# A change to a kernel

A Trainium2 kernel in Tile. Each change is traced through the code before it is run; then its result is given, and at the end why.

## The kernel

This version passes the check below.

~~~python
from contextlib import ExitStack
import numpy as np
import concourse.bass as bass
import concourse.tile as tile
from concourse import mybir
from concourse.masks import make_identity
from concourse._compat import with_exitstack
F32 = mybir.dt.float32
F32R = mybir.dt.float32r
U8 = mybir.dt.uint8
AF = mybir.ActivationFunctionType
ALU = mybir.AluOpType
AX = mybir.AxisListType
PSUM = bass.MemoryType.PSUM
P = 128
FMAX = float(np.finfo(np.float32).max)
@with_exitstack
def decoder_layer(
    ctx: ExitStack,
    tc: tile.TileContext,
    x: bass.AP,
    cx: bass.AP,
    qw: bass.AP,
    qs: bass.AP,
    kw: bass.AP,
    ks: bass.AP,
    vw: bass.AP,
    vs: bass.AP,
    ow: bass.AP,
    os_: bass.AP,
    wqd: bass.AP,
    wqk: bass.AP,
    wkvd: bass.AP,
    wvu: bass.AP,
    u1: bass.AP,
    v1: bass.AP,
    u2: bass.AP,
    v2: bass.AP,
    b1: bass.AP,
    b2: bass.AP,
    out: bass.AP,
):
    nc = tc.nc
    B, S, E = x.shape
    NT = B * S // P
    TB = S // P
    EC = E // P
    H, KVH, HD = 32, 8, 32
    KVD = KVH * HD
    XH, XD = 16, 64
    R = u1.shape[1]
    RC = R // P
    INTER = u2.shape[0]
    NF = (INTER + P - 1) // P
    FULL = INTER // P
    LAST = INTER - FULL * P
    xf = x.rearrange("b (t p) e -> (b t) p e", p=P)
    cf = cx.rearrange("b (t p) e -> (b t) p e", p=P)
    of = out.rearrange("b (t p) e -> (b t) p e", p=P)
    const = ctx.enter_context(tc.tile_pool(name="const", bufs=1, side="left"))
    stat = ctx.enter_context(tc.tile_pool(name="stat", bufs=1, side="left"))
    small = ctx.enter_context(tc.tile_pool(name="small", bufs=4, side="left"))
    dram = ctx.enter_context(tc.tile_pool(name="dram", bufs=1, space=bass.MemoryType.DRAM))
    wt = ctx.enter_context(tc.tile_pool(name="weights", bufs=1, side="right"))
    psA = ctx.enter_context(tc.tile_pool(name="psA", bufs=2, space=PSUM))
    psB = ctx.enter_context(tc.tile_pool(name="psB", bufs=1, space=PSUM))
    pss = ctx.enter_context(tc.tile_pool(name="pss", bufs=4, space=PSUM))
    pso = ctx.enter_context(tc.tile_pool(name="pso", bufs=1, space=PSUM))
    xin = ctx.enter_context(tc.tile_pool(name="x_in", bufs=4, side="left"))
    wk_ = ctx.enter_context(tc.tile_pool(name="work", bufs=1, side="left"))
    ident = const.tile([P, P], F32, name="ident")
    make_identity(nc, ident)
    ones = const.tile([P, P], F32, name="ones")
    nc.gpsimd.memset(ones, 1.0)
    mhalf = const.tile([P, TB], F32, name="mhalf")
    nc.gpsimd.memset(mhalf, -0.5)
    sel = const.tile([8, TB, P], F32, name="sel")
    nc.gpsimd.memset(sel, 1.0)
    for t in range(TB):
        nc.gpsimd.affine_select(
            sel[:, t, :], sel[:, t, :], [[1, P]], ALU.is_ge, 0.0,
            base=4 * t * 32, channel_multiplier=-32,
        )
        nc.gpsimd.affine_select(
            sel[:, t, :], sel[:, t, :], [[-1, P]], ALU.is_ge, 0.0,
            base=31 - 4 * t * 32, channel_multiplier=32,
        )
    x1 = dram.tile([NT, P, E], F32, name="x1")
    x2 = dram.tile([NT, P, E], F32, name="x2")
    dve, act = nc.vector.tensor_copy, nc.scalar.copy
    turn = [0]
    def bank(shape, name):
        turn[0] += 1
        if turn[0] % 3 == 1:
            return psB.tile(shape, F32, tag="psB", name=name)
        return psA.tile(shape, F32, tag="psA", name=name)
    def moments(mv, j, xs):
        st = small.tile([P, 2, 6], F32, tag="st", name="st")
        for h in range(2):
            nc.vector.bn_stats(st[:, h, :], xs[:, h * 512 : (h + 1) * 512])
        nc.vector.bn_aggr(mv[:, j, :], st.rearrange("p a b -> p (a b)"))
    def inv_std(rs, mv):
        nc.gpsimd.tensor_scalar_add(rs, mv[:, :, 1], 1e-5)
        nc.gpsimd.tensor_tensor(rs, rs, mhalf[:, : rs.shape[1]], ALU.pow)
    idle, credit = [], [0.0]
    def need(st):
        while not st.ready:
            idle.pop(0)()
    def statistics(st, mv, rs, tiles, first=False):
        st.ready = False
        def piece(j, h):
            if h == 0:
                st.six = small.tile([P, 2, 6], F32, tag="st", name="st")
            nc.vector.bn_stats(st.six[:, h, :], tiles[j][:, h * 512 : (h + 1) * 512])
            if h == 1:
                nc.vector.bn_aggr(mv[:, j, :], st.six.rearrange("p a b -> p (a b)"))
                if j == TB - 1:
                    inv_std(rs, mv)
                    st.ready = True
        pieces = [lambda j=j, h=h: piece(j, h) for j in range(TB) for h in range(2)]
        idle[:] = pieces + idle if first else idle + pieces
    mv2 = [stat.tile([P, TB, 2], F32, name=f"mv2_{b}") for b in range(B)]
    rs2 = [stat.tile([P, TB], F32, name=f"rs2_{b}") for b in range(B)]
    mv3 = [stat.tile([P, TB, 2], F32, name=f"mv3_{b}") for b in range(B)]
    rs3 = [stat.tile([P, TB], F32, name=f"rs3_{b}") for b in range(B)]
    def normed_half(x_, mv, rs, h):
        xn = wk_.tile([P, 512], F32, tag="xn", name="xn", bufs=2)
        nc.vector.tensor_scalar(
            xn, x_[:, h * 512 : (h + 1) * 512], mv, rs, ALU.subtract, ALU.mult
        )
        return xn
    def four_T(src, name):
        ps = bank([P, 4, P], name)
        for k in range(4):
            nc.tensor.transpose(ps[:, k, :], src[:, k * P : (k + 1) * P], ident)
        return ps
    class State:
        pass
    later, ripe = [], []
    def settle():
        now = list(ripe)
        ripe[:] = later
        later.clear()
        for f in now:
            f()
    class Part:
        def __init__(self, us, main, ahead=None):
            self.us, self.main, self.todo = us, main, ahead
        def ahead(self):
            if self.todo is not None:
                self.todo()
                self.todo = None
    queue = []
    def run_part():
        settle()
        p = queue.pop(0)
        p.ahead()
        if queue:
            queue[0].ahead()
        p.main()
        credit[0] += p.us
        while idle and credit[0] > 1.7:
            credit[0] -= 1.7
            idle.pop(0)()
        if not idle:
            credit[0] = 0.0
    qT_w = [wt.tile([P, EC, P], F32R, tag=f"qw{c}", name=f"qT_w{c}") for c in range(EC)]
    kT_w = wt.tile([P, EC, KVD], F32R, tag="kw", name="kT_w")
    vT_w = wt.tile([P, EC, KVD], F32R, tag="vw", name="vT_w")
    oT_w = wt.tile([P, EC, E], F32R, tag="ow", name="oT_w")
    v_sc = wt.tile([P, KVD], F32, tag="v_sc", name="v_sc")
    o_sc = wt.tile([P, E], F32, tag="o_sc", name="o_sc")
    def load_x(b):
        out = []
        for t in range(TB):
            xs = xin.tile([P, E], F32, tag="xin", name="xs")
            nc.sync.dma_start(xs, xf[b * TB + t])
            out.append(xs)
        return out
    xb, xr = {}, {}
    prow = wk_.tile([20, P], F32, tag="z", name="prow", bufs=2)
    for gh in range(2):
        nc.sync.dma_start(
            prow[gh * 4 : (gh + 1) * 4, :].rearrange("r (j d) -> r j d", d=HD),
            qs[gh * 512 : (gh + 1) * 512].rearrange("(j r d) -> r j d", j=4, r=4),
        )
    nc.sync.dma_start(prow[8:10, :], ks.rearrange("(c p) -> c p", p=P))
    nc.sync.dma_start(prow[10:12, :], vs.rearrange("(c p) -> c p", p=P))
    nc.sync.dma_start(prow[12:20, :], os_.rearrange("(c p) -> c p", p=P))
    pcol = wt.tile([P, 20], F32, name="pcol")
    ps = bank([P, 20], "ps_p")
    nc.tensor.transpose(ps, prow, ident[:20, :20])
    nc.vector.tensor_copy(pcol, ps)
    scol = wt.tile([P, 20], F32, name="scol")
    blocks = []
    def block(put, t, col, w, q=False, o=False):
        a = State()
        a.put, a.t, a.col, a.rows, a.q, a.o = put, t, col, w, q, o
        blocks.append(a)
    def columns(dst, t):
        return lambda e0: dst[:, e0 : e0 + 4, t * P : (t + 1) * P]
    for t in range(2):
        block(columns(kT_w, t), t, 8 + t, kw)
    for c in range(2):
        block(columns(qT_w[c], 0), c, c, qw, q=True)
    for t in range(2):
        block(columns(vT_w, t), t, 10 + t, vw)
    for c in range(2, EC):
        block(columns(qT_w[c], 0), c, c, qw, q=True)
    for t in range(EC):
        block(columns(oT_w, t), t, 12 + t, ow, o=True)
    room = ["oh1a", "oh1b", "ol1a", "ol1b", "oh0b", "ol0b", "oh0a", "ol0a"]
    where = room + room[:6] + room[:4] + room[:2]
    after = {}
    for i in range(len(room), len(where)):
        last = max(k for k in range(i) if where[k] == where[i])
        after.setdefault(last, []).append(i)
    def weight_load(i):
        a = blocks[i]
        a.w = wk_.tile([P, E], F32, tag=where[i], name="w")
        if a.q:
            gh, r = a.t // 4, a.t % 4
            for j in range(4):
                r0 = ((gh * 4 + j) * 4 + r) * HD
                nc.sync.dma_start(a.w[j * HD : (j + 1) * HD, :], a.rows[r0 : r0 + HD, :])
        elif a.o:
            rows = a.rows[a.t * P : (a.t + 1) * P, :]
            for c in range(EC):
                nc.sync.dma_start(
                    a.w[:, c * P : (c + 1) * P].rearrange("p (j d) -> p j d", d=HD),
                    rows.rearrange("p (g j r d) -> p g r j d", g=2, j=4, r=4)[:, c // 4, c % 4],
                )
        else:
            nc.sync.dma_start(a.w, a.rows[a.t * P : (a.t + 1) * P, :])
    def weight_sum(i):
        a = blocks[i]
        total = small.tile([P, 1], F32, tag="rs", name="total")
        nc.vector.tensor_reduce(total, a.w, AX.X, ALU.add, apply_absolute_value=True)
        s = small.tile([P, 1], F32, tag="s", name="s")
        nc.vector.tensor_scalar(s, total, 1.0 / E, 1e-8, ALU.mult, ALU.max)
        nc.gpsimd.tensor_scalar_mul(total, total, 0.0)
        nc.gpsimd.tensor_add(s, s, total)
        nc.gpsimd.tensor_mul(scol[:, a.col : a.col + 1], s, pcol[:, a.col : a.col + 1])
    def weight_turn(i):
        a = blocks[i]
        for h in range(2):
            nc.scalar.activation(
                a.put(4 * h), four_T(a.w[:, h * 512 : (h + 1) * 512], "ps_w"), AF.Sign
            )
    def weight_next(i):
        weight_turn(i)
        weight_sum(i)
        for k in after.get(i, []):
            weight_load(k)
    def scale_part(col0, n, dst):
        box = {}
        def ahead():
            box["dg"] = wk_.tile([P, n, P], F32, tag="xn", name="dg", bufs=2)
            for k in range(n):
                nc.gpsimd.tensor_scalar_mul(
                    box["dg"][:, k, :], ident, scol[:, col0 + k : col0 + k + 1]
                )
        def main():
            ps = bank([P, n, P], "ps_d")
            for k in range(n):
                nc.tensor.matmul(ps[:, k, :], ones, box["dg"][:, k, :], start=True, stop=True)
            nc.vector.tensor_copy(dst, ps.rearrange("p k c -> p (k c)"))
        return Part(0.3 * n, main, ahead)
    def weight(i):
        return Part(1.1, lambda: weight_next(i))
    def split(hi, lo, src):
        nc.scalar.copy(hi, src)
        nc.vector.tensor_sub(lo, src, hi)
    def nan_to_num(dst, y, shape, then):
        fin = wk_.tile(shape, U8, tag="fin", name="fin", bufs=2)
        tmp = wk_.tile(shape, F32, tag="z", name="tmp", bufs=2)
        nc.vector.tensor_scalar(dst, y, 0.0, 1e6, ALU.max, ALU.min)
        nc.gpsimd.tensor_scalar(tmp, y, 0.0, -1e6, ALU.min, ALU.max)
        nc.gpsimd.tensor_add(dst, dst, tmp)
        nc.vector.tensor_scalar(fin, y, 0.0, 0.0, ALU.mult, ALU.is_equal)
        def finish():
            nc.vector.copy_predicated(dst, fin, y)
            if then is not None:
                then()
        later.append(finish)
    def ln_parts(st, b):
        def ahead(q):
            t, h = q // 2, q % 2
            need(st)
            st.xn = getattr(st, "xn", {})
            st.xn[q] = normed_half(xb[b][t], st.mv[:, t, 0:1], st.rs[:, t : t + 1], h)
        def main(q):
            t, h = q // 2, q % 2
            if q == 0:
                st.xh = wk_.tile([P, EC, S], F32R, tag="xh", name="xh")
                st.xl = wk_.tile([P, EC, S], F32R, tag="xl", name="xl")
            ps = four_T(st.xn.pop(q), "ps_t")
            e4, t4 = slice(h * 4, (h + 1) * 4), slice(t * P, (t + 1) * P)
            split(st.xh[:, e4, t4], st.xl[:, e4, t4], ps)
        return [Part(0.5, lambda q=q: main(q), lambda q=q: ahead(q)) for q in range(2 * TB)]
    def ln_moments(st, b):
        st.mv = small.tile([P, TB, 2], F32, tag="mv1", name="mv1")
        st.rs = small.tile([P, TB], F32, tag="rs1", name="rs1")
        statistics(st, st.mv, st.rs, xb[b], first=True)
    def proj_T(st, w, col0, dst, then=None):
        box = {}
        def main(i):
            if i == 0:
                box["ps"] = bank([P, 2, S], "ps_q")
                box["y"] = wk_.tile([P, 2, S], F32, tag="y", name="y", bufs=2)
            ps, y = box["ps"], box["y"]
            for e in range(EC):
                for x_ in (st.xh, st.xl):
                    nc.tensor.matmul(
                        ps[:, i, :],
                        w(i, e),
                        x_[:, e, :],
                        start=(e == 0 and x_ is st.xh),
                        stop=(e == EC - 1 and x_ is st.xl),
                    )
            if i == 1:
                for k in range(2):
                    nc.scalar.activation(
                        y[:, k, :], ps[:, k, :], AF.Copy,
                        scale=scol[:, col0 + k : col0 + k + 1],
                    )
                nan_to_num(dst(), y, [P, 2, S], then)
        return [Part(2.0, lambda i=i: main(i)) for i in range(2)]
    def first_chunk(st, w, col, dst, scale=None):
        ps = bank([P, S], "ps_q1")
        for e in range(EC):
            for x_ in (st.xh, st.xl):
                nc.tensor.matmul(
                    ps, w(e), x_[:, e, :],
                    start=(e == 0 and x_ is st.xh),
                    stop=(e == EC - 1 and x_ is st.xl),
                )
        y = wk_.tile([P, S], F32, tag="y", name="y1", bufs=2)
        nc.scalar.activation(y, ps, AF.Copy, scale=scol[:, col : col + 1])
        fin = wk_.tile([P, S], U8, tag="fin", name="fin", bufs=2)
        tmp = wk_.tile([P, S], F32, tag="z", name="tmp", bufs=2)
        nc.vector.tensor_scalar(dst, y, 0.0, 1e6, ALU.max, ALU.min)
        nc.vector.tensor_scalar(tmp, y, 0.0, -1e6, ALU.min, ALU.max)
        nc.vector.tensor_scalar(fin, y, 0.0, 0.0, ALU.mult, ALU.is_equal)
        nc.vector.tensor_add(dst, dst, tmp)
        nc.vector.copy_predicated(dst, fin, y)
        if scale is not None:
            nc.vector.tensor_scalar_mul(dst, dst, scale)
    def q_parts(st, c0):
        return proj_T(
            st, lambda i, e: qT_w[c0 + i][:, e, :], c0, lambda: st.qT[:, c0 : c0 + 2, :]
        )
    K_SCALE = float(1.0 / np.sqrt(np.float32(HD)))
    def k_parts(st):
        def dst():
            st.kT = wk_.tile([P, 2, S], F32, tag="kT", name="kT", bufs=2)
            st.qT = wk_.tile([P, EC, S], F32, tag="qT", name="qT", bufs=2)
            return st.kT
        def then():
            nc.vector.tensor_scalar_mul(st.kT, st.kT, K_SCALE)
        return proj_T(st, lambda i, e: kT_w[:, e, i * P : (i + 1) * P], 8, dst, then)
    def v_parts(st):
        box = {}
        def main(t):
            if t == 0:
                box["ps"] = bank([P, TB, KVD], "ps_v")
                box["y"] = wk_.tile([P, TB, KVD], F32, tag="y", name="y", bufs=2)
            ps, y = box["ps"], box["y"]
            for e in range(EC):
                for x_ in (st.xh, st.xl):
                    nc.tensor.matmul(
                        ps[:, t, :],
                        x_[:, e, t * P : (t + 1) * P],
                        vT_w[:, e, :],
                        start=(e == 0 and x_ is st.xh),
                        stop=(e == EC - 1 and x_ is st.xl),
                    )
            if t == TB - 1:
                for k in range(TB):
                    nc.vector.tensor_mul(y[:, k, :], ps[:, k, :], v_sc)
                st.v = wk_.tile([P, TB, KVD], F32, tag="v", name="v", bufs=2)
                nan_to_num(st.v, y, [P, TB, KVD], None)
        return [Part(2.0, lambda t=t: main(t)) for t in range(TB)]
    def o_parts(st, t, h):
        b = st.b
        g = b * TB + t
        box = {}
        def main(half):
            if half == 0:
                box["ps"] = bank([P, 512], "ps_o")
            ps = box["ps"]
            for c in range(half * EC // 2, (half + 1) * EC // 2):
                for o_ in (st.oh, st.ol):
                    nc.tensor.matmul(
                        ps,
                        o_[c // 4][:, c % 4, t * P : (t + 1) * P],
                        oT_w[:, c, h * 512 : (h + 1) * 512],
                        start=(c == 0 and o_ is st.oh),
                        stop=(c == EC - 1 and o_ is st.ol),
                    )
            if half:
                y = wk_.tile([P, 512], F32, tag="y", name="y", bufs=2)
                nc.vector.tensor_mul(y, ps, o_sc[:, h * 512 : (h + 1) * 512])
                z = wk_.tile([P, 512], F32, tag="z", name="z", bufs=2)
                def then():
                    xs = xr[b][t][:, h * 512 : (h + 1) * 512]
                    nc.gpsimd.tensor_add(xs, xs, z)
                    if h == 1:
                        later.append(leave)
                def leave():
                    nc.gpsimd.dma_start(x1[g], xr[b][t])
                    if t == TB - 1:
                        statistics(xts[b], mv2[b], rs2[b], xr[b])
                nan_to_num(z, y, [P, 512], then)
        return [Part(2.0, lambda i=i: main(i)) for i in range(2)]
    def turned(p):
        ps = bank([P, TB, S], "ps_pt")
        for k in range(TB):
            for t in range(TB):
                nc.tensor.transpose(
                    ps[:, k, t * P : (t + 1) * P], p[:, t, k * P : (k + 1) * P], ident
                )
        pT = wk_.tile([P, TB, S], F32, tag="pT", name="pT", bufs=4)
        nc.scalar.copy(pT, ps)
        return pT
    class Self:
        def __init__(self, st, c):
            self.st, self.c = st, c
        def scores(self):
            st, c = self.st, self.c
            s = [pss.tile([P, TB, S], F32, tag="pss", name="s") for _ in range(4)]
            for t in range(TB):
                for j in range(4):
                    p0 = 32 * j
                    nc.tensor.matmul(
                        s[j][:, t, :],
                        st.qT[p0 : p0 + 32, c, t * P : (t + 1) * P],
                        st.kT[p0 : p0 + 32, c // 4, :],
                        start=True,
                        stop=True,
                    )
            return s
        def sums(self):
            self.po = pso.tile([P, 2, S], F32, tag="pso", name="po")
            nc.tensor.transpose(self.po[:8, 1, :P], self.sm.rearrange("p t j -> p (t j)"), ident)
            self.rT = wk_.tile([8, P], F32, tag="rT", name="rT")
            nc.vector.tensor_copy(self.rT, self.po[:8, 1, :P])
        def weighted(self, pTs):
            for k in range(TB):
                for j in range(4):
                    g, p0 = 4 * (self.c // 4) + j, 32 * j
                    nc.tensor.matmul(
                        self.po[p0 : p0 + 32, 0, :],
                        self.st.v[:, k, g * HD : (g + 1) * HD],
                        pTs[j][:, k, :],
                        start=(k == 0),
                        stop=(k == TB - 1),
                    )
        def early(self):
            for t in range(TB):
                nc.tensor.matmul(
                    self.po[:, 1, t * P : (t + 1) * P], sel[:, t, :], self.rT,
                    start=True, stop=True,
                )
            self.rb = wk_.tile([P, S], F32, tag="rb", name="rb")
            nc.scalar.copy(self.rb, self.po[:, 1, :])
        def late(self):
            st, c = self.st, self.c
            if c == 0:
                i = st.b % 2
                st.oh, st.ol = [
                    [wk_.tile([P, 4, S], F32R, tag=f"{n}{i}{h}", name=n) for h in "ab"]
                    for n in ("oh", "ol")
                ]
            nc.vector.tensor_mul(self.rb, self.po[:, 0, :], self.rb)
            split(st.oh[c // 4][:, c % 4, :], st.ol[c // 4][:, c % 4, :], self.rb)
    class Cross:
        def __init__(self, st, c):
            self.st, self.c = st, c
        def scores(self):
            st, c = self.st, self.c
            s = [pss.tile([P, TB, S], F32, tag="pss", name="s") for _ in range(4)]
            for i in range(2):
                for t in range(TB):
                    for j in range(2):
                        p0 = XD * j
                        nc.tensor.matmul(
                            s[2 * i + j][:, t, :],
                            st.cqk[p0 : p0 + XD, 2 * c + i, t * P : (t + 1) * P],
                            st.ckv[p0 : p0 + XD, :],
                            start=True,
                            stop=True,
                        )
            return s
        def sums(self):
            pass
        def weighted(self, pTs):
            self.po = pso.tile([P, 2, S], F32, tag="pso", name="po")
            for i in range(2):
                for k in range(TB):
                    for j in range(2):
                        nc.tensor.matmul(
                            self.po[XD * j : XD * (j + 1), i, :],
                            self.st.ckvT[:, k, :],
                            pTs[2 * i + j][:, k, :],
                            start=(k == 0),
                            stop=(k == TB - 1),
                        )
        def early(self):
            self.ol = wk_.tile([P, 2, S], F32, tag=("oh0a", "oh0b")[self.c % 2], name="ol")
            nc.vector.tensor_copy(self.ol, self.po)
        def late(self):
            ps = bank([P, TB, 4 * XD], "ps_o")
            for t in range(TB):
                for i in range(2):
                    nc.tensor.matmul(
                        ps[:, t, i * P : (i + 1) * P],
                        self.ol[:, i, t * P : (t + 1) * P],
                        xw.wvu[:, 2 * self.c + i, :],
                        start=True,
                        stop=True,
                    )
            y = wk_.tile([P, TB, 4 * XD], F32, tag="y", name="y", bufs=2)
            nc.vector.tensor_mul(
                y.rearrange("p t (h d) -> p (t h) d", h=4),
                ps.rearrange("p t (h d) -> p (t h) d", h=4),
                self.sm.rearrange("p t h -> p (t h)").unsqueeze(2).to_broadcast([P, 4 * TB, XD]),
            )
            for t in range(TB):
                xs = self.st.x[t][:, self.c * 4 * XD : (self.c + 1) * 4 * XD]
                nc.gpsimd.tensor_add(xs, xs, y[:, t, :])
    def step(cur, prev, parts, extra=None):
        s = cur.scores()
        nm = small.tile([P, 4, TB], F32, tag="nm", name="nm")
        cur.sm = small.tile([P, TB, 4], F32, tag="sm", name="sm")
        due = prev.prev if prev is not None else None
        if due is not None:
            due.early()
        pTs = []
        for j in range(4):
            nc.vector.tensor_reduce(nm[:, j, :], s[j], AX.X, ALU.max, negate=True)
            if prev is not None:
                pTs.append(turned(prev.p[j]))
        for p in queue[: min(parts, 2)]:
            p.ahead()
        if due is not None:
            due.late()
        cur.p, cur.prev = [], prev
        exps = []
        def exp(j, t):
            if t == 0:
                cur.p.append(wk_.tile([P, TB, S], F32, tag="p", name="p", bufs=4))
            nc.scalar.activation(
                cur.p[j][:, t, :], s[j][:, t, :], AF.Exp,
                bias=nm[:, j, t : t + 1], accum_out=cur.sm[:, t, j : j + 1],
            )
        exps = [(j, t) for j in range(4) for t in range(TB)]
        pe, sc = 0.0, 1.0
        for k in range(parts):
            pe += queue[0].us
            while exps and sc < pe:
                exp(*exps.pop(0))
                sc += 0.49
            run_part()
            if k == 0 and prev is not None:
                prev.sums()
            if k == 0 and extra is not None:
                extra()
        for e in exps:
            exp(*e)
        if not parts:
            if prev is not None:
                prev.sums()
            if extra is not None:
                extra()
        nc.vector.reciprocal(cur.sm, cur.sm)
        if prev is not None:
            prev.weighted(pTs)
            prev.prev = None
        return cur
    xw = State()
    xs_of = {}
    def cross_weights():
        w = wt.tile([P, 2, E], F32, tag="kw", name="w_down")
        xw.wqd = w[:, 0, :].rearrange("p (e l) -> p e l", e=EC)
        xw.wkvd = w[:, 1, :].rearrange("p (e a l) -> p e a l", e=EC, a=2)
        w = wt.tile([P, 2, E], F32, tag="vw", name="w_up")
        xw.wqk = w[:, 0, :]
        xw.wvu = w[:, 1, :].rearrange("p (i c) -> p i c", i=EC)
        nc.gpsimd.memset(w[:, 1, :], 0.0)
        nc.sync.dma_start(xw.wqd, wqd.rearrange("(e p) l -> p e l", p=P))
        nc.sync.dma_start(xw.wqk, wqk)
        for i in range(2):
            nc.sync.dma_start(xw.wkvd[:, :, i, :], wkvd.rearrange("(e p) l -> p e l", p=P))
        for j in range(2):
            nc.sync.dma_start(
                xw.wvu[XD * j : XD * (j + 1), :, XD * j : XD * (j + 1)],
                wvu.rearrange("l (i j d) -> l i j d", j=2, d=XD)[:, :, j, :],
            )
    def cross_x(st):
        st.x = []
        if st.b >= 3:
            need(fbs[(st.b - 3) // 2].half[(st.b - 3) % 2])
        for t in range(TB):
            xs = wt.tile([P, E], F32, tag=f"qw{2 * (st.b % 3) + t}", name="x1t")
            nc.sync.dma_start(xs, x1[st.b * TB + t])
            st.x.append(xs)
    def cross_c(st):
        st.c = []
        for t in range(TB):
            c = wt.tile([P, E], F32, tag=f"qw{6 + t}", name="c")
            nc.sync.dma_start(c, cf[st.b * TB + t])
            st.c.append(c)
    def ctx_parts(st, copies):
        def main(q):
            t, h = q // 2, q % 2
            if q == 0:
                st.cT = wk_.tile([P, EC, S], F32, tag="xh", name="cT")
            ps = four_T(st.c[t][:, h * 512 : (h + 1) * 512], "ps_c")
            copies[h](st.cT[:, h * 4 : (h + 1) * 4, t * P : (t + 1) * P], ps)
        return [Part(0.5, lambda q=q: main(q)) for q in range(2 * TB)]
    def ckv_part(st):
        def main():
            ps = bank([P, S], "ps_k")
            for e in range(EC):
                nc.tensor.matmul(
                    ps,
                    xw.wkvd[:, e].rearrange("p a l -> p (a l)"),
                    st.cT[:, e, :],
                    start=(e == 0),
                    stop=(e == EC - 1),
                )
            both = wk_.tile([P, 2, S], F32, tag="kT", name="ckv", bufs=2)
            st.ckv = both[:, 0, :]
            st.ckvT = both[:, 1, 0:P].rearrange("p (k l) -> p k l", k=TB)
            nc.vector.tensor_copy(st.ckv, ps)
        return [Part(3.5, main)]
    def ckvT_part(st):
        def main():
            ps = bank([P, TB, XD], "ps_kt")
            for k in range(TB):
                nc.tensor.transpose(
                    ps[:, k, :], st.ckv[0:XD, k * P : (k + 1) * P], ident[0:XD, 0:XD]
                )
            nc.vector.tensor_copy(st.ckvT, ps)
        return [Part(0.3, main)]
    def lnx_parts(st):
        def ahead(q):
            t, h = q // 2, q % 2
            need(st)
            st.xn = getattr(st, "xn", {})
            st.xn[q] = normed_half(st.x[t], mv2[st.b][:, t, 0:1], rs2[st.b][:, t : t + 1], h)
        def main(q):
            t, h = q // 2, q % 2
            if q == 0:
                st.xT = wk_.tile([P, EC, S], F32, tag="xl", name="xT")
            ps = four_T(st.xn.pop(q), "ps_t")
            dve(st.xT[:, h * 4 : (h + 1) * 4, t * P : (t + 1) * P], ps)
        return [Part(0.5, lambda q=q: main(q), lambda q=q: ahead(q)) for q in range(2 * TB)]
    def cq_part(st):
        def main():
            ps = bank([P, S], "ps_q")
            for e in range(EC):
                nc.tensor.matmul(
                    ps, xw.wqd[:, e, :], st.xT[:, e, :], start=(e == 0), stop=(e == EC - 1)
                )
            st.cq = wk_.tile([P, S], F32, tag="v", name="cq", bufs=2)
            nc.vector.tensor_scalar_mul(st.cq, ps, 1.0 / 8.0)
        return [Part(3.5, main)]
    def cqk_parts(st, copies):
        def main(i):
            if i == 0:
                st.cqk = wk_.tile([P, EC, S], F32, tag="qT", name="cqk", bufs=2)
            ps = bank([P, 2, S], "ps_qk")
            for k in range(2):
                c = 2 * i + k
                nc.tensor.matmul(
                    ps[:, k, :], xw.wqk[:, c * P : (c + 1) * P], st.cq, start=True, stop=True
                )
            copies[i % 2](st.cqk[:, 2 * i : 2 * i + 2, :], ps)
        return [Part(0.9, lambda i=i: main(i)) for i in range(EC // 2)]
    def x_leave(st):
        for t in range(TB):
            nc.gpsimd.dma_start(x2[st.b * TB + t], st.x[t])
        statistics(fbs[st.b // 2].half[st.b % 2], mv3[st.b], rs3[st.b], st.x)
    BT = 2 * TB
    W = BT * P
    NB = NT // BT
    fw = State()
    def v1_of(r, i, f, n):
        if r == 0:
            return fw.v1a[:, i * INTER + f * P : i * INTER + f * P + n]
        return fw.v1b[i][f // 8][:, (f % 8) * P : (f % 8) * P + n]
    def ffn_load_a():
        w = wt.tile([P, EC * E], F32, tag="ow", name="w_ffn")
        fw.v1a = w[:, 0 : 2 * INTER]
        fw.u1 = w[:, 2 * INTER : 2 * INTER + EC * R].rearrange("p (e r) -> p e r", e=EC)
        nc.sync.dma_start(fw.u1, u1.rearrange("(e p) r -> p e r", p=P))
        nc.sync.dma_start(fw.v1a, v1[0:P, :])
        fw.b2 = wt.tile([P, E], F32, tag="o_sc", name="b2_sb")
        nc.sync.dma_start(fw.b2, b2.partition_broadcast(P))
    def ffn_load_b():
        tags = ["oh1a", "oh1b", "ol1a", "ol1b", "ol0a", "ol0b"]
        fw.v1b = []
        for i in range(2):
            row = []
            for k in range(3):
                n = min(1024, INTER - k * 1024)
                w = wk_.tile([P, 1024], F32, tag=tags[i * 3 + k], name="v1b")
                c0 = i * INTER + k * 1024
                nc.sync.dma_start(w[:, 0:n], v1[P : 2 * P, c0 : c0 + n])
                row.append(w)
            fw.v1b.append(row)
    def ffn_bias_load():
        fw.b1_row = wk_.tile([2 * NF, P], F32, tag="rT", name="b1_row")
        nc.gpsimd.memset(fw.b1_row, 0.0)
        for i in range(2):
            nc.sync.dma_start(
                fw.b1_row[i * NF : i * NF + FULL, :],
                b1[i * INTER : i * INTER + FULL * P].rearrange("(c p) -> c p", p=P),
            )
            if LAST:
                nc.sync.dma_start(
                    fw.b1_row[i * NF + FULL : i * NF + FULL + 1, 0:LAST],
                    b1[i * INTER + FULL * P : (i + 1) * INTER].unsqueeze(0),
                )
    def ffn_bias():
        ps = bank([P, 2 * NF], "ps_b")
        nc.tensor.transpose(ps, fw.b1_row, ident[: 2 * NF, : 2 * NF])
        fw.b1 = wt.tile([P, 2 * NF], F32, tag="v_sc", name="b1_col")
        nc.vector.tensor_copy(fw.b1, ps)
    fw.u2 = []
    def u2_load(k, tile):
        w = tile.rearrange("p (f r) -> p f r", r=R)
        f0 = 4 * k
        n = min(4, FULL - f0)
        nc.sync.dma_start(
            w[:, 0:n, :], u2[f0 * P : (f0 + n) * P, :].rearrange("(f p) r -> p f r", p=P)
        )
        if LAST and f0 + n == FULL and n < 4:
            nc.sync.dma_start(w[0:LAST, n, :], u2[FULL * P : INTER, :])
        fw.u2.append(w)
    def ffn_load_u2():
        for k in range(4):
            u2_load(k, xin.tile([P, E], F32, tag="xin", name="u2_sb"))
    def ffn_load_end():
        for k in range(4, (NF + 3) // 4):
            u2_load(k, wk_.tile([P, E], F32, tag=("oh0a", "oh0b")[k - 4], name="u2_sb"))
    def ffn_load_v2():
        fw.v2 = wt.tile([P, RC, E], F32, tag="kw", name="v2_sb")
        for r in range(RC):
            nc.sync.dma_start(fw.v2[:, r, :], v2[r * P : (r + 1) * P, :])
    fbs = []
    for i in range(NB):
        fb = State()
        fb.i = i
        fb.half = [State(), State()]
        fbs.append(fb)
    def ffn_x(fb):
        while idle:
            idle.pop(0)()
        fb.x = []
        for j in range(BT):
            xs = wt.tile([P, E], F32, tag=f"qw{4 * ((fb.i + 1) % 2) + j}", name="x2t")
            nc.sync.dma_start(xs, x2[fb.i * BT + j])
            fb.x.append(xs)
    def head_parts(fb):
        def ahead(q):
            j, h = q // 2, q % 2
            b = fb.i * 2 + j // TB
            need(fb.half[j // TB])
            fb.xn = getattr(fb, "xn", {})
            fb.xn[q] = normed_half(
                fb.x[j], mv3[b][:, j % TB, 0:1], rs3[b][:, j % TB : j % TB + 1], h
            )
        def main(q):
            j, h = q // 2, q % 2
            if q == 0:
                fb.xT = [
                    wk_.tile([P, 4, W], F32, tag="qT", name="xT0", bufs=2),
                    wk_.tile([P, 4, W], F32, tag="xl", name="xT1"),
                ]
            ps = psA.tile([P, 4, P], F32, tag="psA", name="ps_t")
            xn = fb.xn.pop(q)
            for k in range(4):
                nc.tensor.transpose(ps[:, k, :], xn[:, k * P : (k + 1) * P], ident)
            (dve if h else act)(fb.xT[h][:, :, j * P : (j + 1) * P], ps)
        def factor(r):
            if r == 0:
                if fb.i % 2 == 0:
                    fb.pT = wk_.tile([P, RC, W], F32, tag="xh", name="pT")
                else:
                    fb.pT = fw.late[:, 0:RC, :]
            ps = psA.tile([P, W], F32, tag="psA", name="ps_p")
            for e in range(EC):
                nc.tensor.matmul(
                    ps,
                    fw.u1[:, e, r * P : (r + 1) * P],
                    fb.xT[e // 4][:, e % 4, :],
                    start=(e == 0),
                    stop=(e == EC - 1),
                )
            (dve if r else act)(fb.pT[:, r, :], ps)
        return [Part(0.5, lambda q=q: main(q), lambda q=q: ahead(q)) for q in range(2 * BT)] + [
            Part(7.0, lambda r=r: factor(r)) for r in range(RC)
        ]
    def hidden(fb, f):
        n = P if f < FULL else LAST
        hs = []
        for i in range(2):
            ps = pss.tile([P, W], F32, tag="pss", name="ps_h")
            for r in range(RC):
                nc.tensor.matmul(
                    ps[:n],
                    v1_of(r, i, f, n),
                    fb.pT[:, r, :],
                    start=(r == 0),
                    stop=(r == RC - 1),
                )
            hs.append(ps)
        bg = fw.b1[:n, f : f + 1]
        bu = fw.b1[:n, NF + f : NF + f + 1]
        sg = wk_.tile([P, W], F32, tag="p", name="sg", bufs=4)
        nc.scalar.activation(sg[:n], hs[0][:n], AF.Sigmoid, bias=bg)
        nc.vector.scalar_tensor_tensor(sg[:n], hs[0][:n], bg, sg[:n], ALU.add, ALU.mult)
        ac = wk_.tile([P, W], F32, tag="pT", name="ac", bufs=4)
        nc.vector.scalar_tensor_tensor(ac[:n], hs[1][:n], bu, sg[:n], ALU.add, ALU.mult)
        return ac, n
    def down(fb, f, ac, n):
        if f == 0:
            fb.zs = [
                pso.tile([P, W], F32, tag="pso", name="ps_z0"),
                psB.tile([P, W], F32, tag="psB", name="ps_z1"),
            ]
        for r in range(RC):
            nc.tensor.matmul(
                fb.zs[r],
                fw.u2[f // 4][:n, f % 4, r * P : (r + 1) * P],
                ac[:n],
                start=(f == 0),
                stop=(f == NF - 1),
            )
        if f == NF - 1:
            fb.zT = fw.late[:, RC : 2 * RC, :]
            for r, copy in enumerate((dve, act)):
                copy(fb.zT[:, r, :], fb.zs[r])
    def tail(fb, j):
        for h in range(E // 512):
            ps = psA.tile([P, 512], F32, tag="psA", name="ps_o")
            for r in range(RC):
                nc.tensor.matmul(
                    ps,
                    fb.zT[:, r, j * P : (j + 1) * P],
                    fw.v2[:, r, h * 512 : (h + 1) * 512],
                    start=(r == 0),
                    stop=(r == RC - 1),
                )
            y = wk_.tile([P, 512], F32, tag="y", name="y", bufs=2)
            nc.vector.tensor_add(y, ps, fw.b2[:, h * 512 : (h + 1) * 512])
            xs = fb.x[j][:, h * 512 : (h + 1) * 512]
            nc.gpsimd.tensor_add(xs, xs, y)
        nc.sync.dma_start(of[fb.i * BT + j], fb.x[j])
    sts, xts = [], []
    for b in range(B):
        for l in (sts, xts):
            st = State()
            st.b = b
            l.append(st)
    def mixed(a, b):
        out = []
        for i in range(max(len(a), len(b))):
            out += a[i : i + 1] + b[i : i + 1]
        return out
    def o_all(st):
        return [o_parts(st, t, h) for t in range(TB) for h in range(2)]
    def self_plan(b):
        st = sts[b]
        if b == 0:
            nxt = sts[1]
            v0 = v_parts(st)
            ln, k, v = ln_parts(nxt, 1), k_parts(nxt), v_parts(nxt)
            return [
                [weight(4), weight(5), v0[0], scale_part(10, 2, v_sc)]
                + [weight(6), v0[1], weight(7)],
                mixed(q_parts(st, 2) + q_parts(st, 4), [weight(8), weight(9), weight(10)]),
                mixed(q_parts(st, 6), [weight(11), weight(12)]),
                ln[:2] + [weight(13)] + ln[2:],
                mixed(k, [weight(14), weight(15)]),
                mixed(v, [weight(16), weight(17)]),
                mixed(q_parts(nxt, 0), [weight(18), scale_part(12, 4, o_sc[:, 0:512])])
                + [weight(19)],
                mixed(q_parts(nxt, 2), [scale_part(16, 4, o_sc[:, 512:1024])]),
            ]
        o = o_all(sts[b - 1])
        if b + 1 < B:
            nxt = sts[b + 1]
            ln = ln_parts(nxt, b + 1)
            return [
                q_parts(st, 4) + q_parts(st, 6),
                mixed(o[0], ln[:2]),
                mixed(o[1], ln[2:]),
                k_parts(nxt),
                o[2] + v_parts(nxt),
                o[3],
                q_parts(nxt, 0),
                q_parts(nxt, 2),
            ]
        x0 = xts[0]
        ln = lnx_parts(x0)
        return [
            q_parts(st, 4) + q_parts(st, 6),
            o[0],
            o[1],
            mixed(o[2], ln[:2]),
            mixed(o[3], ln[2:]),
            ctx_parts(x0, (dve, act)) + ckv_part(x0),
            cq_part(x0) + ckvT_part(x0),
            cqk_parts(x0, (dve, act)),
        ]
    o7 = []
    def cross_plan(b):
        if b + 1 == B:
            hp = head_parts(fbs[0])
            return [hp[0:4], hp[4:8], hp[8:9], hp[9:10]]
        x_ = xts[b + 1]
        o = o_all(sts[B - 1]) if b == 0 else o7
        o7[:] = o
        c, ln = ctx_parts(x_, (dve, act)), lnx_parts(x_)
        k, q, t, u = ckv_part(x_), cq_part(x_), ckvT_part(x_), cqk_parts(x_, (dve, act))
        if b == 0:
            return [c + k, mixed(o[0], ln[:2]), ln[2:] + q, t + u + o[1]]
        return [c + ln[:2], k + ln[2:], q + (o[b + 1] if b < 3 else []), t + u]
    def self_extra(b, c):
        if b == 0 and c == 1:
            return lambda: ln_moments(sts[1], 1)
        if b + 2 < B and c == EC - 1:
            return lambda: ln_moments(sts[b + 2], b + 2)
    def cross_extra(b, c):
        if c == 2 and b:
            return lambda: x_leave(xts[b - 1])
        if b == 4 and c == 1:
            return ffn_bias
    def self_loads(b, c):
        if c == 0 and b and b - 1 not in xr:
            xr[b - 1] = load_x(b - 1)
        if c == 4 and b + 2 < B:
            xb[b + 2] = load_x(b + 2)
        if b == B - 2 and c == 6:
            cross_weights()
        if b == B - 1:
            if c == 1:
                cross_x(xts[0])
                cross_c(xts[0])
            if c == 2:
                cross_x(xts[1])
                xr[b] = load_x(b)
    def cross_loads(b, c):
        if c == 1 and b + 2 < B:
            cross_c(xts[b + 2])
        if c == 3 and b + 2 < B:
            cross_x(xts[b + 2])
        if c == 0:
            if b == 0:
                cross_c(xts[1])
            if b == 2:
                ffn_load_a()
            if b == 3:
                ffn_load_b()
                ffn_bias_load()
            if b == 4:
                ffn_load_u2()
        if b == B - 2 and c == 3:
            ffn_x(fbs[0])
            ffn_load_v2()
    with tc.manual_schedule(
        engines={
            mybir.EngineType.PE,
            mybir.EngineType.DVE,
            mybir.EngineType.Activation,
            mybir.EngineType.Pool,
            mybir.EngineType.SP,
        }
    ):
        st = sts[0]
        xb[0] = load_x(0)
        for i in range(len(room)):
            weight_load(i)
        ln_moments(st, 0)
        need(st)
        weight_turn(0)
        st.xh = wk_.tile([P, EC, S], F32R, tag="xh", name="xh")
        st.xl = wk_.tile([P, EC, S], F32R, tag="xl", name="xl")
        lo = []
        for q in range(2 * TB):
            t, h = q // 2, q % 2
            xn = wk_.tile([P, 512], F32, tag="p", name="xn0", bufs=4)
            nc.vector.tensor_scalar(
                xn, xb[0][t][:, h * 512 : (h + 1) * 512],
                st.mv[:, t, 0:1], st.rs[:, t : t + 1], ALU.subtract, ALU.mult,
            )
            ps = pss.tile([P, 4, P], F32, tag="pss", name="ps_t")
            for k in range(4):
                nc.tensor.transpose(ps[:, k, :], xn[:, k * P : (k + 1) * P], ident)
            e4, t4 = slice(h * 4, (h + 1) * 4), slice(t * P, (t + 1) * P)
            nc.scalar.copy(st.xh[:, e4, t4], ps)
            lo.append((st.xl[:, e4, t4], ps, st.xh[:, e4, t4]))
        for a in lo:
            nc.vector.tensor_sub(*a)
        weight_turn(1)
        for i in range(2):
            weight_sum(i)
        for i in range(2):
            for k in after.get(i, []):
                weight_load(k)
        st.kT = wk_.tile([P, 2, S], F32, tag="kT", name="kT", bufs=2)
        st.qT = wk_.tile([P, EC, S], F32, tag="qT", name="qT", bufs=2)
        for i in range(2):
            first_chunk(
                st, lambda e: kT_w[:, e, i * P : (i + 1) * P], 8 + i, st.kT[:, i, :], K_SCALE
            )
            weight_next(2 + i)
        for i in range(2):
            first_chunk(st, lambda e: qT_w[i][:, e, :], i, st.qT[:, i, :])
        xb[1] = load_x(1)
        prev = None
        for kind, sts_, plan, loads, extra, n in (
            (Self, sts, self_plan, self_loads, self_extra, EC),
            (Cross, xts, cross_plan, cross_loads, cross_extra, XH // 4),
        ):
            for b in range(B):
                ps_ = plan(b)
                for p in ps_:
                    queue.extend(p)
                for c in range(n):
                    loads(b, c)
                    prev = step(kind(sts_[b], c), prev, len(ps_[c]), extra(b, c))
        pairs = [(fb, f) for fb in fbs for f in range(NF)]
        acs = {}
        def hidden_next(n):
            acs[n] = hidden(*pairs[n])
        prev.prev.early()
        pTs = [turned(p) for p in prev.p]
        prev.prev.late()
        fw.late = None
        hidden_next(0)
        prev.weighted(pTs)
        hidden_next(1)
        prev.early()
        prev.late()
        ffn_load_end()
        fw.late = wt.tile([P, 2 * RC, W], F32, tag="vw", name="late")
        settle()
        settle()
        lag = 2
        for n in range(2, len(pairs) + lag):
            fb, f = pairs[n] if n < len(pairs) else (None, n)
            if fb is not None:
                hidden_next(n)
                if fb.i == 0 and f == 3:
                    x_leave(xts[B - 1])
                elif idle:
                    idle.pop(0)()
                if fb.i + 1 < NB:
                    if f == 6:
                        ffn_x(fbs[fb.i + 1])
                    if f == 8:
                        hp = head_parts(fbs[fb.i + 1])
                        queue.extend(hp)
                        queue[0].ahead()
                    if 9 <= f < 9 + len(hp):
                        run_part()
            m = n - lag
            down(*pairs[m], *acs.pop(m))
            if fb is not None and fb.i and 2 <= f < 2 + BT:
                tail(fbs[fb.i - 1], f - 2)
        for j in range(BT):
            tail(fbs[NB - 1], j)
_INS = [
    "x", "ctx_4096",
    "L0_attn_q_weight", "L0_attn_q_scale", "L0_attn_k_weight", "L0_attn_k_scale",
    "L0_attn_v_weight", "L0_attn_v_scale", "L0_attn_o_weight", "L0_attn_o_scale",
    "L0_xattn_Wq_d", "L0_xattn_W_qk", "L0_xattn_Wkv_d", "L0_xattn_Wv_u",
    "L0_ffn_U1", "L0_ffn_V1", "L0_ffn_U2", "L0_ffn_V2", "L0_ffn_b1", "L0_ffn_b2",
]
_OUTS = [((8, 256, 1024), "float32")]
def kernel(**inputs):
    import numpy as _np
    import concourse.bacc as _bacc
    import concourse.tile as _tile
    from concourse import mybir as _mybir
    from concourse.bass_utils import run_bass_kernel_spmd as _run
    nc = _bacc.Bacc("TRN2", target_bir_lowering=False, num_devices=1)
    arrays, args = {}, []
    for name in _INS:
        a = _np.ascontiguousarray(inputs[name])
        arrays[f"in_{name}_dram"] = a
        args.append(nc.dram_tensor(f"in_{name}_dram", a.shape, _mybir.dt.from_np(a.dtype), kind="ExternalInput").ap())
    for i, (shape, dtype) in enumerate(_OUTS):
        dt = _mybir.dt.from_np(_np.dtype(dtype))
        args.append(nc.dram_tensor(f"out_{i}_dram", shape, dt, kind="ExternalOutput").ap())
    with _tile.TileContext(nc) as tc:
        decoder_layer(tc, *args)
    r = _run(nc, [arrays], core_ids=[0])
    got = tuple(r.results[0][f"out_{i}_dram"] for i in range(len(_OUTS)))
    return got[0]
~~~

## The check

Each version is built for the chip and then run in the instruction-level simulator with its race detector on. The run must end, and the outputs must be finite and agree with the reference within bounds. A version can fail by a data race, a semaphore race, a deadlock, NaN or inf, wrong values, a read of memory that it has not written, or a refusal by the build. The simulator fills memory that was never written with NaN and refuses most reads of bytes that still belong to an earlier tile. Tile gives a tile its slot at its first write; tiles of one tag take their slots in the order in which the code first writes them, while other ready work may be reordered; a deadlock over slots is found when the kernel is built.

## Change 1, to the kernel above

~~~diff
--- before.py
+++ after.py
@@ -621,20 +621,25 @@
         return [Part(0.5, lambda q=q: main(q)) for q in range(2 * TB)]
     def ckv_part(st):
         def main():
-            ps = bank([P, S], "ps_k")
+            ps = bank([P, P], "ps_k")
             for e in range(EC):
-                nc.tensor.matmul(
-                    ps,
-                    xw.wkvd[:, e].rearrange("p a l -> p (a l)"),
-                    st.cT[:, e, :],
-                    start=(e == 0),
-                    stop=(e == EC - 1),
-                )
+                for t in range(TB):
+                    nc.tensor.matmul(
+                        ps[XD * t : XD * (t + 1), :],
+                        xw.wkvd[:, e, t, :],
+                        st.cT[:, e, t * P : (t + 1) * P],
+                        start=(e == 0),
+                        stop=(e == EC - 1),
+                    )
             both = wk_.tile([P, 2, S], F32, tag="kT", name="ckv", bufs=2)
             st.ckv = both[:, 0, :]
             st.ckvT = both[:, 1, 0:P].rearrange("p (k l) -> p k l", k=TB)
-            nc.vector.tensor_copy(st.ckv, ps)
-        return [Part(3.5, main)]
+            for t in range(TB):
+                here, there = slice(XD * t, XD * (t + 1)), slice(XD * (1 - t), XD * (2 - t))
+                cols = slice(t * P, (t + 1) * P)
+                nc.vector.tensor_copy(st.ckv[here, cols], ps[here, :])
+                nc.sync.dma_start(st.ckv[there, cols], st.ckv[here, cols])
+        return [Part(1.8, main)]
     def ckvT_part(st):
         def main():
             ps = bank([P, TB, XD], "ps_kt")
@@ -687,6 +692,7 @@
     W = BT * P
     NB = NT // BT
     fw = State()
+    COPIES = 2 if 2 * LAST == P else (1 if LAST else 0)
     def v1_of(r, i, f, n):
         if r == 0:
             return fw.v1a[:, i * INTER + f * P : i * INTER + f * P + n]
@@ -719,9 +725,9 @@
                 fw.b1_row[i * NF : i * NF + FULL, :],
                 b1[i * INTER : i * INTER + FULL * P].rearrange("(c p) -> c p", p=P),
             )
-            if LAST:
+            for h in range(COPIES):
                 nc.sync.dma_start(
-                    fw.b1_row[i * NF + FULL : i * NF + FULL + 1, 0:LAST],
+                    fw.b1_row[i * NF + FULL : i * NF + FULL + 1, h * LAST : (h + 1) * LAST],
                     b1[i * INTER + FULL * P : (i + 1) * INTER].unsqueeze(0),
                 )
     def ffn_bias():
@@ -737,8 +743,11 @@
         nc.sync.dma_start(
             w[:, 0:n, :], u2[f0 * P : (f0 + n) * P, :].rearrange("(f p) r -> p f r", p=P)
         )
-        if LAST and f0 + n == FULL and n < 4:
-            nc.sync.dma_start(w[0:LAST, n, :], u2[FULL * P : INTER, :])
+        if f0 + n == FULL and n < 4:
+            for h in range(COPIES):
+                nc.sync.dma_start(
+                    w[h * LAST : (h + 1) * LAST, n, :], u2[FULL * P : INTER, :]
+                )
         fw.u2.append(w)
     def ffn_load_u2():
         for k in range(4):
@@ -806,25 +815,29 @@
         ]
     def hidden(fb, f):
         n = P if f < FULL else LAST
+        halves = COPIES if f == FULL else 1
+        w_ = W // halves
         hs = []
         for i in range(2):
-            ps = pss.tile([P, W], F32, tag="pss", name="ps_h")
+            ps = pss.tile([P, w_], F32, tag="pss", name="ps_h")
             for r in range(RC):
-                nc.tensor.matmul(
-                    ps[:n],
-                    v1_of(r, i, f, n),
-                    fb.pT[:, r, :],
-                    start=(r == 0),
-                    stop=(r == RC - 1),
-                )
+                for h in range(halves):
+                    nc.tensor.matmul(
+                        ps[h * n : h * n + n],
+                        v1_of(r, i, f, n),
+                        fb.pT[:, r, h * w_ : (h + 1) * w_],
+                        start=(r == 0),
+                        stop=(r == RC - 1),
+                    )
             hs.append(ps)
-        bg = fw.b1[:n, f : f + 1]
-        bu = fw.b1[:n, NF + f : NF + f + 1]
-        sg = wk_.tile([P, W], F32, tag="p", name="sg", bufs=4)
-        nc.scalar.activation(sg[:n], hs[0][:n], AF.Sigmoid, bias=bg)
-        nc.vector.scalar_tensor_tensor(sg[:n], hs[0][:n], bg, sg[:n], ALU.add, ALU.mult)
-        ac = wk_.tile([P, W], F32, tag="pT", name="ac", bufs=4)
-        nc.vector.scalar_tensor_tensor(ac[:n], hs[1][:n], bu, sg[:n], ALU.add, ALU.mult)
+        m = n * halves
+        bg = fw.b1[:m, f : f + 1]
+        bu = fw.b1[:m, NF + f : NF + f + 1]
+        sg = wk_.tile([P, w_], F32, tag="p", name="sg", bufs=4)
+        nc.scalar.activation(sg[:m], hs[0][:m], AF.Sigmoid, bias=bg)
+        nc.vector.scalar_tensor_tensor(sg[:m], hs[0][:m], bg, sg[:m], ALU.add, ALU.mult)
+        ac = wk_.tile([P, w_], F32, tag="pT", name="ac", bufs=4)
+        nc.vector.scalar_tensor_tensor(ac[:m], hs[1][:m], bu, sg[:m], ALU.add, ALU.mult)
         return ac, n
     def down(fb, f, ac, n):
         if f == 0:
@@ -832,14 +845,18 @@
                 pso.tile([P, W], F32, tag="pso", name="ps_z0"),
                 psB.tile([P, W], F32, tag="psB", name="ps_z1"),
             ]
-        for r in range(RC):
-            nc.tensor.matmul(
-                fb.zs[r],
-                fw.u2[f // 4][:n, f % 4, r * P : (r + 1) * P],
-                ac[:n],
-                start=(f == 0),
-                stop=(f == NF - 1),
-            )
+        halves = COPIES if f == FULL else 1
+        w_ = W // halves
+        for k in range(RC):
+            for h in range(halves):
+                r = (k + h) % RC
+                nc.tensor.matmul(
+                    fb.zs[r][:, h * w_ : (h + 1) * w_],
+                    fw.u2[f // 4][h * n : h * n + n, f % 4, r * P : (r + 1) * P],
+                    ac[h * n : h * n + n],
+                    start=(f == 0),
+                    stop=(f == NF - 1),
+                )
         if f == NF - 1:
             fb.zT = fw.late[:, RC : 2 * RC, :]
             for r, copy in enumerate((dve, act)):
~~~

### Trace

1. The hunks, in the diff's order.
- `ckv_part`: PSUM tile `ps_k` shrinks from [128,256] to [128,128] (tags psA/psB). There are two matmul groups, on partitions 0-63 and 64-127. Two DVE copies and two new SP-queue SBUF-to-SBUF DMAs write `st.ckv` (tag kT). The part cost goes from 3.5 to 1.8.
- `COPIES`: a new constant.
- `ffn_bias_load`: the last bias row is loaded COPIES times along the columns of `b1_row` (tag rT).
- `u2_load`: the last u2 chunk is loaded COPIES times along partitions.
- `hidden`: for f == FULL the tokens split into halves on partition halves; `ps_h` (pss), `sg` (p) and `ac` (pT) narrow to W/halves.
- `down`: for f == FULL, matmuls go into column halves of `fb.zs[r]` (pso, psB) from partition halves.

2. Constants. The output (8,256,1024) gives TB=2, EC=8, S=256, BT=4, W=512. `fb.zs` has two tiles, so RC=2. INTER is not printed, and it is bounded as follows.
- `ffn_load_b` uses three chunks, so INTER > 2048.
- `w_ffn` holds 8192 columns: 2·INTER + 8·256 ≤ 8192, so INTER ≤ 3072.
- `9 <= f < 9 + len(hp)` with 10 parts needs NF ≥ 19.
- `ffn_load_end` has two tags, so NF ≤ 24.

With INTER=2752, FULL=21, LAST=64, NF=22 and COPIES=2. With LAST neither 0 nor 64, COPIES=1, halves=1, and every FFN hunk reduces to the old code with `r = k`. With LAST=0, f == FULL never occurs because NF=FULL, so no division by zero arises. The steps below take COPIES=2.

3. `ckv_part` values. `xw.wkvd` is `p e a l` with a=2, l=64, and both `a` copies are loaded from the same `wkvd`.
- t=0: lhsT `wkvd[:, e, 0, :]` [128,64], rhs `cT[:, e, 0:128]`, output `ps[0:64]`, which is ckv for tokens 0-127.
- t=1: output `ps[64:128]`, which is ckv for tokens 128-255.

The old tile held the same 64 rows twice over 256 tokens, so each new block is a correct quarter of it.

4. Do two open groups in one bank clear each other's bits? At e=0 both matmuls have `start=True`. The Trainium skill, "PSUM — Partial Sum Buffer", states that a starting matmul clears the bank only on the quadrants it writes, and that groups in different quadrants are independent. t=0 clears quadrants 0-1, and t=1 clears quadrants 2-3. At e=1..7 each adds onto its own bits. Both use K=128, so both are the same row tile and different column tiles, which may share a bank.

5. Filling `st.ckv`.
- t=0: here=0:64, there=`slice(64,128)`, cols 0:128. The copy writes [0:64, 0:128], and the DMA writes [64:128, 0:128].
- t=1: here=64:128, there=`slice(0,64)`, cols 128:256. The copy writes [64:128, 128:256], and the DMA writes [0:64, 128:256].

All four quarters are written once, and they are disjoint. The copies keep input and output on the same start partition. The DMA touches SBUF only, moves partitions through dim 0, and has runs of 512 bytes in one dtype. The readers are `ckvT_part` (`st.ckv[0:XD, k*P:...]`) and `Cross.scores` (`st.ckv[p0:p0+XD, :]`). Both are traced later on the same tile, so Tile's dependency tracking makes them wait on the DMA's completion.

6. Can the new DMAs stall the SP queue into a cycle? SP runs in program order under `manual_schedule`. Each DMA waits on a DVE copy traced just before it. That copy waits on earlier matmuls and on a kT slot. The first write of `both` is still a DVE copy at the same program point, so slot order is unchanged. Earlier SP loads (`cross_x`, `cross_c`, `load_x`) need slots freed by readers. Could a reader be traced after the new DMA and depend on it?
- `cross_c(xts[b+2])` at c=1 reuses qw6/qw7, read by `ctx_parts(xts[b+1])` in step c=0, which was traced earlier.
- `cross_x(xts[b+2])` at c=3 reuses the slot of `xts[b-1]`. That slot is read by `x_leave` at c=2 and by statistics that `need(...)` forces out first.
- `xr[7] = load_x(7)` at self c=2 precedes `ckv_part(x0)` at c=5. The four xin slots are held by xr[6] and by xb[7]. xb[7] was consumed in batch 6, so its two slots are free.
- `ffn_load_a` at b=2, c=0 reuses tag ow. It precedes the ckv DMA at c=1, while the last reader `o[3]` runs at b=2, c=2. This needs its own step.

7. `w_ffn` against `oT_w`. `cross_plan` puts `o[b+1]` in step c=2 for b=1 and b=2: b=1 runs o[2] and b=2 runs o[3]. So `ffn_load_a` at (b=2, c=0) blocks SP until the matmuls of o[3], and for `fw.b2` (tag o_sc) until its `tensor_mul`, traced at (2,2). Behind it on SP sit `cross_c(xts[4])` at (2,1) and then the new ckv DMAs for xts[3] in step (2,1). Does o[3] depend on those DMAs through PE order? Between them PE runs the scores, the `turned` transposes, the weighted and `late` matmuls of xts[2], `lnx` transposes, and `cq_part(xts[3])`. None of these reads ckv of xts[3]; its first reader is `ckvT_part` at (2,3), after o[3]. On DVE, the t=1 copy writes bytes disjoint from the t=0 DMA's [64:128, 0:128] destination and its [0:64, 0:128] source. With region-level tracking it does not wait, and o[3] completes and frees SP. If Tile ordered that copy behind the first DMA, a cycle would close: DVE → DMA → SP blocked → o[3]'s DVE multiply. The tracker's granularity is not printed. Its handling of disjoint partition and column ranges points to no edge.

8. Other tag reuses ahead of a ckv DMA.
- `ffn_load_b` at (3,0) takes oh1a, oh1b, ol1a, ol1b, the tiles of batch 7 last read by o[3], and ol0a/b. All are finished earlier.
- `ffn_bias_load` takes rT, last used in Self.
- `ffn_load_u2` at (4,0) takes xin. xr[7] leaves through `later`, and its statistics are forced by `need(xts[7])` or by idle credit. The lower cost 1.8 cuts that credit. The 8 pieces are queued around (3,0). The credit from (3,1) to (3,3) is about 1.8+1, 3.5, 0.3+3.6 ≈ 10, plus 3 at (3,0), and the queue is shared with `x_leave` pieces. Some pieces may therefore trail past (4,0). They run on DVE and GpSimd without needing SP, and ckv for xts[5] is first read at (4,3), so the margin is narrow but plausible.

9. Bias and u2 copies. `b1_row[i*NF+21, 0:64]` and `[64:128]` both receive the tail, so the transposed `fw.b1[:128, 21]` repeats it. `u2_load(5)` has f0=20, n=1 and 21==FULL, and writes `w[0:64,1]` and `w[64:128,1]`. These are read as `fw.u2[5][..., 1, ...]`.

10. `hidden`, f=21: ps is [128,256]. h=0 writes partitions 0-63 from tokens 0-255, and h=1 writes 64-127 from tokens 256-511. The groups sit in disjoint quadrants, each with its own start. m=128 covers only written rows, and all SBUF operands start at partition 0.

11. `down`, f=21, `start=False`. The issue order is (h0→zs0 cols 0:256), (h1→zs1 cols 256:512), (h0→zs1 cols 0:256), (h1→zs0 cols 256:512). All four (r,h) pairs appear, with lhsT and rhs on matching partitions and the bits set since f=0. Do different row tiles meet in one bank? The same skill page warns that this collides. zs1 is written by row tile 64-127 at matmul 2 and by row tile 0-63 at matmul 3, back to back. Matmul 3 follows matmul 1 on its own row tile, but nothing printed makes it wait for matmul 2 to complete. Tile gives two PE instructions queue order only, which does not cover different row tiles. Matmul 4 into zs0 likewise has no semaphore against matmul 1.

12. Weighing. The values close in steps 3-5 and 9-10. The cycles in steps 7-8 are possible but rest on unprinted behaviour. Step 11 shows writes from two row tiles into one bank × quadrant with no wait, and it is certain whenever LAST=64, the case the change is written for. The forecast is a PSUM bank conflict in `down` at f=21.

Verdict before the run: it fails with a data race (chance of passing: 42 in 100).

### Result

The version failed with a data race.

~~~text
PsumBankConflict: PSUM bank conflict (core 0): PE WRITE(ps_z1_13043) and the earlier PE WRITE(ps_z1_13043) both use PSUM bank 2, partitions 0-31, and nothing orders them: the earlier instruction is PE instruction #6508 and engine PE is only synchronized with PE instructions through #6494. PSUM collision: two Tensor Engine matmuls from different row tiles (stationary operands at SBUF partitions 64 and 0, tiling mode 64x128) write the same PSUM bank quadrant (partitions 0-127 and 0-127) without ordering. The PE array runs different row tiles of one tiling mode concurrently; on trn2 this is NRT error 1004 (PSUM_COLLISION) at 4 or more fp32 columns per matmul and silently wrong sums at 1-2 columns.
Prior Instruction I-13428 :  PE Matmult wait:S[DMAHW3_49]>=448 out=[dt.float32@ps_z1_13043_set+256:[[512, 128], [1, 256]]] in=[dt.float32@ac_13399_set+16384:[[256, 64], [1, 256]], dt.float32@u2_sb_13026_set+65920:[[1024, 64], [1, 128]]] start_tensor_calc=False stop_tensor_calc=True tile_size=(64, 128) tile_position=(64, 0) 
Current Instruction I-13429 :  PE Matmult out=[dt.float32@ps_z1_13043_set:[[512, 128], [1, 256]]] in=[dt.float32@ac_13399_set:[[256, 64], [1, 256]], dt.float32@u2_sb_13026_set+384:[[1024, 64], [1, 128]]] start_tensor_calc=False stop_tensor_calc=True tile_size=(64, 128) tile_position=(0, 0)  update:S[PE_49]+=3
~~~

## Trying a fix

Step 11 found this fault. I-13428 is its matmul 2, stationary rows from partition 64 into columns 256:512 of ps_z1; I-13429 is matmul 3, rows from partition 0 into columns 0:256 of that bank. The row tiles need separate banks.

~~~diff
--- before.py
+++ after.py
@@ -846,15 +846,19 @@
                 psB.tile([P, W], F32, tag="psB", name="ps_z1"),
             ]
-        halves = COPIES if f == FULL else 1
+        halves = max(COPIES, 1) if f >= FULL - 1 else 1
         w_ = W // halves
-        for k in range(RC):
+        if f == FULL and halves == 2:
+            fb.zx = psA.tile([P, RC, w_], F32, tag="psA", name="ps_zx")
+        for r in range(RC):
             for h in range(halves):
-                r = (k + h) % RC
+                apart = f == FULL and h > 0
+                cols = slice(h * w_, (h + 1) * w_)
+                rows = slice(h * n, h * n + n) if f == FULL else slice(0, n)
                 nc.tensor.matmul(
-                    fb.zs[r][:, h * w_ : (h + 1) * w_],
-                    fw.u2[f // 4][h * n : h * n + n, f % 4, r * P : (r + 1) * P],
-                    ac[h * n : h * n + n],
-                    start=(f == 0),
-                    stop=(f == NF - 1),
+                    fb.zx[:, r, :] if apart else fb.zs[r][:, cols],
+                    fw.u2[f // 4][rows, f % 4, r * P : (r + 1) * P],
+                    ac[rows, 0:w_] if f == FULL else ac[rows, cols],
+                    start=(f == 0 or apart),
+                    stop=(f == NF - 1 or h > 0),
                 )
         if f == NF - 1:
@@ -862,4 +866,7 @@
             for r, copy in enumerate((dve, act)):
                 copy(fb.zT[:, r, :], fb.zs[r])
+            if COPIES == 2:
+                right = fb.zT[:, :, w_:W]
+                nc.vector.tensor_add(right, right, fb.zx)
     def tail(fb, j):
         for h in range(E // 512):
~~~

Row tile 0 now writes only zs[0] and zs[1]; row tile 64 writes only ps_zx, exactly one 2 KiB bank, whose earlier psA readers are already traced. The add takes one PSUM input. Column-split matmuls at f=20 let the right half end its group there. Remaining risks are stop flags within a shared bank, and a wrong value or ordering fault after the old stopping point. Chance of passing: 84 in 100.

The patched version stopped with an error in the simulator.

~~~text
RuntimeError: I-13430: start=False matmul into ps_z0_13042 outside an open accumulation group in that PSUM bank (none started, already stopped, or the data belongs to another group): missing start=True?
~~~

### A second try, on top of the first

The first patch removed the reported row-tile conflict from the code, but fell short: it split f=20 by columns and put stop=True on its h=1 matmul. The new message names ps_z0, a start=False matmul and no open group in that bank. Likely I-13430 is the f=21 matmul into columns 0:256: f=20 closed the right half, and that stop closed the bank's group, not just its columns. The code then continued with start=False. The message does not print its f or columns. One matmul, last in the bank, must carry the only stop, and it should cover all 512 columns so that both halves end with it. The repair runs the tail chunk FULL before FULL - 1: the left half is added mid-group, ps_zx takes the right half, and the full-width chunk 20 stops and evacuates each zs bank.

~~~diff
--- before.py
+++ after.py
@@ -846,5 +846,5 @@
                 psB.tile([P, W], F32, tag="psB", name="ps_z1"),
             ]
-        halves = max(COPIES, 1) if f >= FULL - 1 else 1
+        halves = COPIES if f == FULL else 1
         w_ = W // halves
         if f == FULL and halves == 2:
@@ -860,12 +860,12 @@
                     ac[rows, 0:w_] if f == FULL else ac[rows, cols],
                     start=(f == 0 or apart),
-                    stop=(f == NF - 1 or h > 0),
-                )
-        if f == NF - 1:
+                    stop=(f == FULL - 1 or apart),
+                )
+        if f == FULL - 1:
             fb.zT = fw.late[:, RC : 2 * RC, :]
             for r, copy in enumerate((dve, act)):
                 copy(fb.zT[:, r, :], fb.zs[r])
             if COPIES == 2:
-                right = fb.zT[:, :, w_:W]
+                right = fb.zT[:, :, W // 2 : W]
                 nc.vector.tensor_add(right, right, fb.zx)
     def tail(fb, j):
@@ -1059,5 +1059,6 @@
                     loads(b, c)
                     prev = step(kind(sts_[b], c), prev, len(ps_[c]), extra(b, c))
-        pairs = [(fb, f) for fb in fbs for f in range(NF)]
+        order = [*range(FULL - 1), *range(FULL, NF), FULL - 1]
+        pairs = [(fb, f) for fb in fbs for f in order]
         acs = {}
         def hidden_next(n):
~~~

Each zs bank gets start at f=0 and one stop at f=20, full width, with the half-width f=21 between them. ps_zx holds a psA slot for one more step, when no head or tail part uses psA. The hidden loop's conditions concern f up to 18, so the swap leaves them alone. Remaining risks are a half-width matmul inside the group, and values not yet compared. Chance of passing: 84 in 100.

The patched version passed the check.

The passing check confirms separate banks for the two row tiles, one stop in each zs bank, and values within bounds; no chip ran it. It cures the fault and keeps the matmuls of the two row tiles alternating, with no wait added between them. It costs one `psA` bank and an extra add per block, and it changes the order of the chunks. The message prints no f for I-13430, but in the first patch only the f=21 matmul into the left columns writes ps_z0 with `start=False` after a stop there. "it should cover all 512 columns" is unproven: in the first try the stop on one column half closed the other half's group too.

## Why change 1 failed

The Trainium skill, "PSUM — Partial Sum Buffer", has the rule: different row tiles of one tiling mode run concurrently and collide in one bank × quadrant, with error 1004 at four or more fp32 columns. These matmuls write 256, so a chip would be harmed. The original kernel was safe because its last chunk used `ac[:n]` alone, one row tile.

The first try showed a second rule. The simulator refused here a `start=False` matmul in a bank whose accumulation group was already stopped on the quadrants it writes, so a stop on one column half does not leave the other half open. The same page says that `last_mm` has no observable effect on the chip, so this refusal concerns the declared group, while the row-tile collision concerns the hardware.

The trace in hindsight. Step 11 decided it, naming the reported pair. Two details are false, and neither touched the verdict. Step 8 counts 8 pieces, but `statistics` makes TB·2 = 4. Step 6 names `xb[7]` as holding xin slots when `xr[7]` loads, but `xr[6]` had already taken those slots, so `xr[7]` follows `xr[5]`.

Step 2 guessed INTER=2752; the message confirms `tile_size=(64, 128)` and 256 columns, so LAST=64 and COPIES=2, and its `u2_sb` column offset 384 = 1·256 + 128 gives FULL % 4 = 1, which with step 2's bounds leaves FULL=21 and INTER=2752. Step 7 rested on the unprinted tracker granularity, and step 8 on a rough credit count. The run reached `down`, so neither cycle arose, and the interleaved groups of steps 4 and 10 raised no conflict. Both tries leave `ckv_part` and `hidden` alone, and the patched version passed. The `ps_z0` pair of step 11 (matmuls 1 and 4) was not reached in the first run; in the patched version the row tile at partition 64 writes neither zs bank, so that pair is gone too.

To carry over. When a change splits a matmul's contraction rows into partition halves, list in issue order the row tile and PSUM bank of each matmul. Two different row tiles of one tiling mode must not write one bank × quadrant with only PE queue order between them, even at disjoint columns. When a repair moves or splits matmuls, list the start and stop flags of each bank as well.
